# A change to a kernel

A Trainium2 kernel in raw Bass. Each change is traced through the code before it is run; then its result is given, and at the end why.

## The inputs

The reference program's inputs, by name, type and shape:

~~~text
x: float32 [32, 32, 512]
ctx_1024: float32 [32, 257, 512]
mask_Bx1xS2_if1: int32 [32, 1, 257]
L0_xattn_Wq: float32 [512, 512]
L0_xattn_bq: float32 [512]
L0_xattn_Wk: float32 [512, 512]
L0_xattn_bk: float32 [512]
L0_xattn_Wv: float32 [512, 512]
L0_xattn_bv: float32 [512]
L0_xattn_Wo: float32 [512, 512]
L0_xattn_bo: float32 [512]
L0_attn_qkv_weights: float32 [512, 1536]
L0_ffn_q_w: float32 [512, 512]
L0_ffn_q_b: float32 [512]
L0_ffn_k_w: float32 [512, 256]
L0_ffn_k_b: float32 [256]
L0_ffn_v_w: float32 [512, 256]
L0_ffn_v_b: float32 [256]
L0_ffn_o_w: float32 [512, 512]
L0_ffn_o_b: float32 [512]
L0_ffn_router_w: float32 [512, 8]
L0_ffn_router_b: float32 [8]
L0_ffn_w1: float32 [8, 512, 1024]
L0_ffn_b1: float32 [8, 1024]
L0_ffn_w2: float32 [8, 1024, 512]
L0_ffn_b2: float32 [8, 512]
L1_attn_Wq: float32 [2, 128, 512]
L1_attn_Wk: float32 [128, 512]
L1_attn_Wv: float32 [128, 512]
L1_attn_Wo: float32 [512, 256]
L1_ffn_router_w: float32 [8, 512]
L1_ffn_w1: float32 [8, 512, 2048]
L1_ffn_w2: float32 [8, 2048, 512]
~~~

## The kernel

This version passes the check below. Parts that the changes do not touch are left out, as marked.

~~~python
from contextlib import ExitStack
import numpy as np
# ... lines 3 to 8 stand in the diff
ACT = mybir.ActivationFunctionType
X = mybir.AxisListType.X
ds = bass.ds
P = 128
B, S, D = 32, 32, 512
SK = 257
K = D // P
T = B * S // P
NB = P // S
H, DH = 16, 32
G = 4
LAT, KPH = 256, 16
E = 8
ST = 2 * B * S // P + E - 1
F0, F1 = 1024, 2048
HS = 128
EPS = 1e-5
NEG = -1e9
BIG = 3e38
TABLES = {}
_at = 0
for _name, _n in (("ident", P), ("ones", P), ("before", P), ("eye32", 32 * 32), ("eye_tile", T * 32),
                  ("tril", S), ("untril", S), ("cos", HS), ("sin", HS), ("block_causal", P),
                  ("expert_id", E), ("step128", E), ("upto", E * E), ("tile_id", ST)):
    TABLES[_name] = (_at, _n)
    _at += _n
TABLE = _at
def tables():
    p = np.arange(P)
    t = {}
    t["ident"] = np.eye(P)
    t["ones"] = np.ones((P, P))
    t["before"] = p[:, None] < p[None, :]
    t["eye32"] = np.broadcast_to(np.eye(32).reshape(1, -1), (P, 1024))
    t["eye_tile"] = (np.arange(32)[None, None] == NB * np.arange(T)[None, :, None] + (p // S)[:, None, None])
    low = np.tril(np.ones((S, S)))[p % S]
    t["tril"] = low * float(DH) ** -0.5
    t["untril"] = NEG * (1 - low)
    theta = np.float32(10000.0) ** (np.float32(-2.0) * np.arange(0, HS, 2, dtype=np.float32) / np.float32(HS))
    angle = (p % S).astype(np.float32)[:, None] * theta[None]
    t["cos"] = np.repeat(np.cos(angle), 2, axis=1)
    t["sin"] = np.stack([-np.sin(angle), np.sin(angle)], -1)
    t["block_causal"] = np.where((p[:, None] // S == p[None] // S) & (p[None] <= p[:, None]), 0.0, -1e30)
# ... lines 52 to 56 left out
def semaphores(nc, ctx, prefix):
    taken = []
    def give_back():
        nc.clear_and_free_semaphores(taken)
        nc.all_engine_barrier()
    ctx.callback(give_back)
    def sem(name):
        taken.append(nc.alloc_semaphore(prefix + name))
        return taken[-1]
    return sem
class Core:
    def __init__(self, nc, ctx, A):
        self.nc, self.A = nc, A
        self.sb = lambda name, shape, dt=F32: ctx.enter_context(nc.sbuf_tensor(name, shape, dt))
        self.x = self.sb("x", [P, T, D])
# ... lines 72 to 84 stand in the diff
        return self.table[:, a:a + n]
def setup_phase(nc, core):
    with ExitStack() as ctx:
        loaded = ctx.enter_context(nc.semaphore("setup_loaded"))
        cleared = ctx.enter_context(nc.semaphore("setup_cleared"))
        zero_made = ctx.enter_context(nc.semaphore("zero_made"))
        zero = ctx.enter_context(nc.sbuf_tensor("zero", [P, D], F32))
        block = ctx.enter_context(nc.Block())
        @block.vector
        def _(dve):
            dve.memset(zero[:], 0.0).then_inc(zero_made, 1)
        @block.sync
        def _(sp):
            sp.dma_start(core.table[:], core.A["tables"]).then_inc(loaded, 16)
            sp.dma_start(core.x[:], core.A["x"].rearrange("(t p) d -> p t d", p=P)).then_inc(loaded, 16)
# ... lines 100 to 106 stand in the diff
    A = core.A
    x, tab = core.x, core.tab
    with ExitStack() as ctx:
        sb = lambda name, shape, dt=F32: ctx.enter_context(nc.sbuf_tensor("c0_" + name, shape, dt))
        sem = semaphores(nc, ctx, "c0_")
# ... lines 112 to 126 left out
        xT = sb("xT", [P, K, P])
# ... lines 128 to 135 left out
        plast = sb("plast", [P, G, 32])
# ... lines 137 to 143 left out
        O = pb("O", 1)
# ... lines 145 to 149 left out
        cleared = sem("cleared")
# ... lines 151 to 173 left out
        block = ctx.enter_context(nc.Block())
        @block.sync
        def _(sp):
            sp.dma_start(wv[:], A["wv"].rearrange("(k p) n -> p k n", p=P)).then_inc(weights_in, 16)
            sp.dma_start(wq[:], A["wq"].rearrange("(k p) n -> p k n", p=P)).then_inc(weights_in, 16)
            sp.dma_start(wk[:], A["wk"].rearrange("(k p) n -> p k n", p=P)).then_inc(weights_in, 16)
            for r in range(NB):
                sp.dma_start(lastT[:, :, r, :], A["ctx_lastT"]).then_inc(weights_in, 16)
            for t, a in ((bq, "bqT"), (bk, "bkT")):
                sp.dma_start(t[:], A[a]).then_inc(weights_in, 16)
            for t, a in ((bv, "bv"), (bo, "bo")):
                sp.dma_start(t[:], A[a].partition_broadcast(P)).then_inc(weights_in, 16)
            sp.dma_start(wo[:], A["wo"].rearrange("(k p) n -> p k n", p=P)).then_inc(weights_in, 16)
            def loads(j, first):
                if not first:
                    sp.wait_ge(bound_made, j)
                sp.dma_start(maskt[:], A["mask"][ds(j, 1), :].partition_broadcast(P)
                             .rearrange("p a (b k) -> p (a b) k", b=NB)).then_inc(mask_in, 16)
                for b in range(NB):
                    if not first:
                        sp.wait_ge(kv_ready, 24 * j - 24 + 6 * b + 6)
                    sp.dma_start(ctxT[:, b], A["ctxT"][ds(j * NB + b, 1), :, :]
                                 .rearrange("a p n -> p (a n)").rearrange("p (k n) -> p k n", k=K)).then_inc(ctx_in[b], 16)
            loads(0, True)
            with sp.Fori(1, T) as j:
                loads(j, False)
        WEIGHTS = 16 * 12
        @block.gpsimd
        def _(pool):
            pool.memset(mhalf[:], -0.5).then_inc(mhalf_set, 1)
            pool.wait_ge(mhalf_set, 1)
            def rsqrt(j):
                pool.drain()
                pool.wait_ge(var_ready, j + 1)
                pool.tensor_tensor(rstd[:], veps[:], mhalf[:], ALU.pow).then_inc(rstd_ready, 1)
            with pool.Fori(0, T) as j:
                rsqrt(j)
        @block.vector
        def _(dve):
            dve.wait_ge(weights_in, WEIGHTS)
            def norm(j):
# ... lines 215 to 219 left out
                dve.tensor_scalar(veps[:], mv[:, 1:2], EPS, None, ALU.add).then_inc(var_ready, 1)
            def normed(j):
                dve.drain()
                dve.wait_ge(rstd_ready, j + 1)
                dve.tensor_scalar(xn[:], x[:, ds(j, 1), :].rearrange("p a d -> p (a d)"), mv[:, 0:1],
                                  rstd[:, 0:1], ALU.subtract, ALU.mult).then_inc(xn_ready, 1)
            def spread_q(u):
                dve.drain()
                dve.wait_ge(t_ready, u)
                for h in range(NB):
                    rows = slice(S * h, S * h + S)
                    last = dve.tensor_tensor(
# ... lines 232 to 234 left out
                last.then_inc(t_free[0], 1)
            def copy_v(i, p, kt):
                dve.wait_ge(kv_ready, 6 * i + G + kt + 1)
                dve.tensor_tensor(v[:, p, kt, :], KV[:, 1 + kt, :], bv[:], ALU.add).then_inc(v_ready, 1)
            dve.sem_inc(masked, 1)
            dve.sem_inc(o_ready, 1)
            dve.memset(qbd[:], 0.0)
            dve.memset(vlast[:], 0.0).then_inc(cleared, 1)
# ... lines 243 to 245 left out
            for g in range(G):
                rows = slice(S * g, S * g + S)
                last = dve.tensor_tensor(vlast[rows, g, :], O[rows, 0, P * g:P * g + P], bv[rows, P * g:P * g + P], ALU.add)
            last.then_inc(vlast_ready, 1)
# ... lines 250 to 252 left out
            def tile(j, last):
                dve.drain()
                dve.wait_ge(mask_in, 16 * j + 16)
                dve.tensor_scalar(keep[:], maskt[:], 0, BIG, ALU.not_equal, ALU.mult).then_inc(keep_made, 1)
                dve.drain()
                dve.tensor_scalar(bound[:], keep[:], NEG, None, ALU.add).then_inc(bound_made, 1)
                for b in range(NB):
# ... lines 260 to 267 left out
                        dve.drain()
                        dve.tensor_reduce(nmax[:, b % 2, groups], sm[:, b % 2, groups, :], X, ALU.max, negate=True)\
                           .then_inc(max_ready, 1)
                    if b == NB - 1 and not last:
                        spread_q(USES * j + FIRST_USES + Q_USE + 1)
                    dve.drain()
                    dve.wait_ge(exp_done, 2 * i + 2)
                    dve.tensor_tensor(plast[:], tab("eye32").rearrange("p (i n) -> p i n", n=32)[:, ds(i, 1), :].to_broadcast([P, G, 32]),
                                      sm[:, b % 2, :, SK - 1:SK].to_broadcast([P, G, 32]), ALU.mult).then_inc(plast_ready, 1)
                    dve.reciprocal(rinv[:, b % 2, :], rsum[:, b % 2, :])
                    if not (last and b == NB - 1):
                        copy_v(i + 1, (b + 1) % 2, 0)
                        copy_v(i + 1, (b + 1) % 2, 1)
                    if b == 0 and not last:
                        norm(j + 1)
                    if b == 1 and not last:
# ... lines 284 to 288 left out
                    for h in range(NB):
                        rows = slice(S * h, S * h + S)
# ... lines 291 to 295 left out
                dve.wait_ge(t_ready, USES * j + FIRST_USES + use(OUT_USE, last) + 1)
                xt = x[:, ds(j, 1), :].rearrange("p a d -> p (a d)")
                dve.tensor_tensor(xt, xt, TB[:, 1, :], ALU.add).then_inc(t_free[1], 1)
# ... lines 299 to 304 left out
        def _(act):
            act.wait_ge(weights_in, WEIGHTS)
            def copy_k(i, p, g):
                act.wait_ge(kv_ready, 6 * i + g + 1)
                act.activation(kT[:, p, g, :], KV[:, g % 3, 0:SK], ACT.Identity, bias=bk[:, g:g + 1]).then_inc(kT_ready, 1)
            def copy_t(out, u, bank):
                act.wait_ge(t_ready, u)
                act.activation(out, TB[:, bank, 0:out.free_size()], ACT.Copy).then_inc(t_free[bank], 1)
# ... lines 313 to 315 left out
            def tile(j, last):
                for b in range(NB):
                    i = NB * j + b
                    for hf in range(2):
# ... lines 320 to 323 left out
                        for g in range(2 * hf, 2 * hf + 2):
                            op = act.activation(sm[:, b % 2, g, :], sm[:, b % 2, g, :], ACT.Exp,
                                                bias=nmax[:, b % 2, g:g + 1], accum_out=rsum[:, b % 2, g:g + 1])
# ... lines 327 to 339 left out
        def _(pe):
# ... lines 341 to 453 left out
def phase_self0(nc, core):
    A, x, tab = core.A, core.x, core.tab
    with ExitStack() as ctx:
        sb = lambda name, shape, dt=F32: ctx.enter_context(nc.sbuf_tensor("s0_" + name, shape, dt))
        sem = semaphores(nc, ctx, "s0_")
# ... lines 459 to 470 left out
        xn, xT = two("xn", [P, D]), two("xT", [P, K, P])
# ... lines 472 to 496 left out
        block = ctx.enter_context(nc.Block())
# ... lines 498 to 502 left out
        def _(sp):
            for t, a in ((wqkv, "wqkv"), (latw, "lat_w"), (latow, "lat_ow"), (rw, "rw0")):
                sp.dma_start(t[:], A[a].rearrange("(k p) n -> p k n", p=P)).then_inc(weights_in, 16)
            for t, a in ((latb, "lat_b"), (latob, "lat_ob"), (rb, "rb0")):
                sp.dma_start(t[:], A[a].partition_broadcast(P)).then_inc(weights_in, 16)
        @block.gpsimd
        def _(pool):
            pool.memset(mhalf[:], -0.5).then_inc(mhalf_set, 1)
            pool.wait_ge(mhalf_set, 1)
            def rsqrt(n):
                for s in range(2):
                    pool.drain()
                    pool.wait_ge(var_ready[s], n)
                    pool.tensor_tensor(rstd[s][:], veps[s][:], mhalf[:], ALU.pow).then_inc(rstd_ready[s], 1)
            for kept in rows_kept:
                pool.sem_inc(kept, 1)
            with pool.Fori(0, T // 2) as it:
                rsqrt(2 * it + 1)
                rsqrt(2 * it + 2)
                for s in range(2):
                    pool.wait_ge(xn_ready[s], 3 * it + 3)
                    pool.wait_ge(mhalf_set, 1)
                    pool.tensor_copy(core.rows[:, ds(2 * it + s, 1), :].rearrange("p a d -> p (a d)"), xn[s][:])\
                        .then_inc(rows_kept[s], 1)
        @block.vector
        def _(dve):
# ... lines 529 to 573 left out
            with dve.Fori(0, T // 2) as it:
# ... lines 575 to 619 left out
                for s in range(2):
                    dve.drain()
                    dve.wait_ge(at_ready, at_use(it, PV1, s) + 1)
                    for b in range(NB):
                        rows = slice(S * b, S * b + S)
# ... lines 625 to 645 left out
        def _(act):
# ... lines 647 to 654 left out
            with act.Fori(0, T // 2) as it:
# ... lines 656 to 663 left out
                for s in range(2):
                    act.wait_ge(at_ready, at_use(it, SCORE1, s) + 1)
                    for b in range(NB):
                        rows = slice(S * b, S * b + S)
                        op = act.activation(sm[s][rows], AT[rows, b, :].rearrange("p (h k) -> p h k", h=H), ACT.Copy,
                                            scale=float(KPH) ** -0.5)
                    op.then_inc(at_free, 1)
                    act.drain()
                    act.sem_inc(raw_ready[s], 1)
# ... lines 673 to 677 left out
                for s in range(2):
                    act.wait_ge(lshift[s], it + 1)
                    act.activation(lg[s][:], lg[s][:], ACT.Exp, bias=lmax[s][:, 0:1], accum_out=lsum[s][:]).then_inc(lexp[s], 1)
        @block.tensor
        def _(pe):
# ... lines 683 to 697 left out
            def heads(use, lhs, rhs, w):
                pe.wait_ge(at_free, use + 1)
                pe.sem_inc(heads_begun, 1)
                for h in range(H):
                    for b in range(NB):
                        rows = slice(S * b, S * b + S)
# ... lines 704 to 706 left out
            with pe.Fori(0, T // 2) as it:
# ... lines 708 to 744 left out
                for s in range(2):
                    pe.wait_ge(xn_ready[s], 3 * it + 3)
                    transposes(s, it, XT2, xn[s], K)
# ... lines 748 to 759 stand in the diff
        both = sb("both", [P, T, E])
        wsum, winv = sb("wsum", [P, T]), sb("winv", [P, T])
        off = sb("off", [P, T + 1, E])
        over = sb("over", [P, E, E])
        tiles = sb("tiles", [P, E])
        upto, first = sb("upto", [P, E]), sb("first", [P, E])
        pos, posk = sb("pos", [P, T, E]), sb("posk", [P, T, E])
# ... lines 767 to 775 stand in the diff
                dve.max(top[:, t, :], probs[:, t, :])
            dve.drain()
            for t in range(T):
                dve.max_index(idx[:, t, :], top[:, t, :], probs[:, t, :])
# ... lines 780 to 783 left out
            if eps:
                dve.tensor_scalar(wsum[:], wsum[:], eps, None, ALU.add)
                dve.drain()
            dve.reciprocal(winv[:], wsum[:])
            for k in range(2):
# ... lines 789 to 805 stand in the diff
            dve.tensor_tensor(over[:], tab("upto").rearrange("p (a b) -> p a b", a=E),
                              tiles[:].unsqueeze(1).to_broadcast([P, E, E]), ALU.mult)
            dve.drain()
            dve.tensor_reduce(upto[:], over[:], X, ALU.add)
# ... lines 810 to 820 left out
            dve.tensor_tensor(pos[:], pos[:], first[:].unsqueeze(1).to_broadcast([P, T, E]), ALU.add)
            for k in range(2):
                dve.drain()
                dve.tensor_tensor(posk[:], pos[:], pick[:, k], ALU.mult)
# ... lines 825 to 1011 stand in the diff
        sb = lambda name, shape, dt=F32: ctx.enter_context(nc.sbuf_tensor("l1_" + name, shape, dt))
        sem = semaphores(nc, ctx, "l1_")
        sems = lambda name: [sem(f"{name}{s}") for s in range(2)]
        two = lambda name, shape: [sb(f"{name}{s}", shape) for s in range(2)]
# ... lines 1016 to 1022 left out
        xn, xT = two("xn", [P, D]), two("xT", [P, K, P])
# ... lines 1024 to 1038 left out
        r_free = [sems(f"r_free{s}_") for s in range(2)]
# ... lines 1040 to 1047 left out
        block = ctx.enter_context(nc.Block())
        def ready(eng, s, it, n):
            eng.wait_ge(r_ready[s], USES * it + n + 1)
        @block.sync
        def _(sp):
            sp.dma_start(wqkv[:], A["wqkv1"].rearrange("(k p) n -> p k n", p=P)).then_inc(weights_in, 16)
            sp.dma_start(wo[:], A["wo1"].rearrange("(k p) n -> p k n", p=P)).then_inc(weights_in, 16)
            sp.dma_start(rw[:], A["rw1"].rearrange("(k p) n -> p k n", p=P)).then_inc(weights_in, 16)
            sp.dma_start(ctxl[:], A["ctx"].rearrange("b k d -> b (k d)")[:, (SK - 1) * D:SK * D]).then_inc(weights_in, 16)
            def loads(j, first):
                for b in range(NB):
                    if not first:
                        sp.wait_ge(ls_ready, NB * j - NB + b + 1)
                    sp.dma_start(ctxT[:, b], A["ctxT"][ds(j * NB + b, 1), :, :]
                                 .rearrange("a p n -> p (a n)").rearrange("p (k n) -> p k n", k=K)).then_inc(ctxT_in[b], 16)
                for b in range(NB):
                    if not first:
                        sp.wait_ge(lin_used, NB * j - NB + b + 1)
                    sp.dma_start(ctxn[:, b], A["ctx"][ds(j * NB + b, 1), 0:2 * P, :]
                                 .rearrange("a (k p) d -> p (a k) d", p=P)).then_inc(ctxn_in[b], 16)
            loads(0, True)
            with sp.Fori(1, T) as j:
                loads(j, False)
        @block.gpsimd
        def _(pool):
            pool.memset(mhalf[:], -0.5).then_inc(mhalf_set, 1)
            pool.wait_ge(mhalf_set, 1)
            for kept in rows_kept:
                pool.sem_inc(kept, 1)
            with pool.Fori(0, T // 2) as it:
                for k in range(3):
                    for s in range(2):
                        pool.drain()
                        pool.wait_ge(var_ready[s], 3 * it + k + 1)
                        pool.tensor_tensor(rstd[s][:], veps[s][:], mhalf[:], ALU.pow).then_inc(rstd_ready[s], 1)
                for s in range(2):
                    pool.wait_ge(xn_ready[s], 3 * it + 3)
                    pool.wait_ge(mhalf_set, 1)
                    pool.tensor_copy(core.rows[:, ds(2 * it + s, 1), :].rearrange("p a d -> p (a d)"), xn[s][:])\
                        .then_inc(rows_kept[s], 1)
        @block.vector
        def _(dve):
# ... lines 1090 to 1117 left out
                    dve.tensor_scalar(lsl[s][:], tab("eye_tile").rearrange("p (t n) -> p t n", n=32)[:, ds(2 * it + s, 1), :]
                                      .rearrange("p a n -> p (a n)"), ls[s][:, SK - 1:SK], None, ALU.mult).then_inc(lsl_ready[s], 1)
# ... lines 1120 to 1183 left out
        def _(act):
# ... lines 1185 to 1189 left out
            with act.Fori(0, T // 2) as it:
                for s in range(2):
                    copy(s, it, XT0, flat(xT[s]), D)
                for s in range(2):
                    for b in range(NB):
                        rows = slice(S * b, S * b + S)
# ... lines 1196 to 1224 left out
        def _(pe):
# ... lines 1226 to 1240 left out
            with pe.Fori(0, T // 2) as it:
# ... lines 1242 to 1253 left out
                for s in range(2):
# ... lines 1255 to 1258 left out
                    pe.transpose(R[s][LT % 2][0:32, 2 * P:3 * P], lsl[s][:], tab("ident")).then_inc(r_ready[s], 1)
                for s in range(2):
# ... lines 1261 to 1263 left out
                    for b in range(NB):
                        rows = slice(S * b, S * b + S)
# ... lines 1266 to 1271 left out
                    pe.sem_inc(r_ready[s], 1)
# ... lines 1273 to 1308 left out
def build(nc, A, out, stop=5):
    with ExitStack() as ctx:
        core = Core(nc, ctx, A)
        setup_phase(nc, core)
        phase_cross0(nc, core)
# ... lines 1314 to 1328 stand in the diff
        stored = ctx.enter_context(nc.semaphore("stored"))
        block = ctx.enter_context(nc.Block())
        @block.sync
        def _(sp):
            sp.dma_start(out.rearrange("b s d -> (b s) d").rearrange("(t p) d -> p t d", p=P), core.x[:]).then_inc(stored, 16)
            sp.wait_ge(stored, 16)
def layout(**inputs):
# ... lines 1336 to 1338 left out
    ctx = a["ctx_1024"]
    ctxT = ctx.transpose(0, 2, 1)
    heads = lambda w: w.reshape(w.shape[:-1] + (H, DH))[..., :KPH].reshape(w.shape[:-1] + (LAT,))
    d = {
        "tables": tables(),
        "x": c(a["x"].reshape(B * S, D)),
        "ctx": c(ctx),
        "ctxT": c(ctxT.reshape(B, K, P, SK).transpose(0, 2, 1, 3).reshape(B, P, K * SK)),
        "ctx_lastT": c(ctx[:, SK - 1, :].T.reshape(K, P, B).transpose(1, 0, 2)),
        "mask": c(a["mask_Bx1xS2_if1"].reshape(T, NB * SK)),
        "wq": a["L0_xattn_Wq"], "wk": a["L0_xattn_Wk"], "wv": a["L0_xattn_Wv"], "wo": a["L0_xattn_Wo"],
        "bqT": c(a["L0_xattn_bq"].reshape(G, P).T), "bkT": c(a["L0_xattn_bk"].reshape(G, P).T),
        "bv": a["L0_xattn_bv"], "bo": a["L0_xattn_bo"],
        "wqkv": a["L0_attn_qkv_weights"],
        "lat_w": c(np.concatenate([heads(a["L0_ffn_q_w"]), a["L0_ffn_k_w"], a["L0_ffn_v_w"]], axis=1)),
# ... lines 1354 to 1360 stand in the diff
        "w1_1": a["L1_ffn_w1"], "w2_1": a["L1_ffn_w2"],
    }
    return {k: c(v) for k, v in d.items()}
def kernel(**inputs):
# ... lines 1365 to 1368 left out
    A = {k[3:]: nc.dram_tensor(k, v.shape, mybir.dt.from_np(v.dtype), kind="ExternalInput").ap() for k, v in arrays.items()}
# ... lines 1370 to 1373 left out
~~~

## The check

Each version is built for the chip and then run in the instruction-level simulator with its race detector on. The run must end, and the outputs must be finite and agree with the reference within bounds. A version can fail by a data race, a semaphore race, a deadlock, NaN or inf, wrong values, a read of memory that it has not written, or a refusal by the build. The simulator fills memory that was never written with NaN and refuses most reads of bytes that still belong to an earlier tile. The race detector takes semaphore waits and drains, with what follows from them, as order. Queue order serves between TensorE's matmuls and transposes, except in the row-tile case below; on another engine it does not order a compute instruction's write after an earlier compute instruction's read, whatever the distance. It also counts as data races, when nothing orders them, two engines on one PSUM bank and 32-partition quadrant, reads included; two matmuls from different row tiles of one tiling mode into one bank and quadrant; and two Pool instructions in which different Q7 cores both read or both write the same 16 partitions, the cores being counted from each operand's start partition. A wait on an engine's compute instruction covers its earlier compute instructions. Most reads of SBUF or PSUM bytes last written under another tensor's name are refused, padding included.

## Change 1, to the kernel above

~~~diff
--- before.py
+++ after.py
@@ -3,6 +3,7 @@
 import concourse.bass as bass
 from concourse import mybir
 F32 = mybir.dt.float32
+F32R = mybir.dt.float32r
 I32 = mybir.dt.int32
 U32 = mybir.dt.uint32
 ALU = mybir.AluOpType
@@ -72,13 +73,12 @@
         self.rows = self.sb("rows", [P, T, D])
         self.probs = self.sb("probs", [P, T, E])
         self.table = self.sb("table", [P, TABLE])
-        self.come = [ctx.enter_context(nc.semaphore(f"come{t}")) for t in range(T)]
         self.slot = self.sb("slot", [P, 2, T], U32)
         self.gate = self.sb("gate", [P, T, 2])
         self.expert_of = self.sb("expert_of", [1, ST], I32)
         self.tiles_before = self.sb("tiles_before", [1, E], I32)
         dram = lambda name, rows: nc.dram_tensor(name, [rows, D], F32, kind="Internal").ap()
-        self.sent = [dram(f"sent{n}", ST * P) for n in range(2)]
+        self.sent = [dram(f"sent{n}", (ST + 1) * P) for n in range(2)]
         self.back = [dram(f"back{n}", ST * P) for n in range(2)]
     def tab(self, name):
         a, n = TABLES[name]
@@ -100,7 +100,7 @@
             sp.wait_ge(zero_made, 1)
             for sent in core.sent:
                 sp.dma_start(sent.rearrange("(t p) d -> p t d", p=P),
-                             zero[:].unsqueeze(1).to_broadcast([P, ST, D])).then_inc(cleared, 16)
+                             zero[:].unsqueeze(1).to_broadcast([P, ST + 1, D])).then_inc(cleared, 16)
             sp.wait_ge(loaded, 32)
             sp.wait_ge(cleared, 32)
 def phase_cross0(nc, core):
@@ -748,12 +748,18 @@
                 for s in range(2):
                     read(s, it, XT2)
                     product(s, it, ULOG, [xT[s][:, k, :] for k in range(K)], [rw[:, k, :] for k in range(K)], E)
-def phase_route(nc, core, n, eps):
-    tab, probs = core.tab, core.probs
+def phase_mixture(nc, core, n, F, biased, eps, scale):
+    A, tab, probs, x = core.A, core.tab, core.probs, core.x
     TE = T * E
+    NF, NC = F // P, F // 512
+    HALF = 2
+    PIECES = 2 * NC * HALF
+    RING = 4
+    w1d, w2d = A[f"w1_{n}"], A[f"w2_{n}"]
     with ExitStack() as ctx:
-        sb = lambda name, shape, dt=F32: ctx.enter_context(nc.sbuf_tensor(f"r{n}_{name}", shape, dt))
-        sem = semaphores(nc, ctx, f"r{n}_")
+        sb = lambda name, shape, dt=F32: ctx.enter_context(nc.sbuf_tensor(f"x{n}_{name}", shape, dt))
+        sem = semaphores(nc, ctx, f"x{n}_")
+        psum = lambda name, banks: ctx.enter_context(nc.psum_tensor(f"x{n}_{name}", [P, banks, 512], F32))
         top, idx = sb("top", [P, T, E]), sb("idx", [P, T, E], U32)
         idxf = sb("idxf", [P, T, 2])
         pick = sb("pick", [P, 2, T, E])
@@ -767,9 +773,61 @@
         slotf = sb("slotf", [P, 2, T])
         cmp = sb("cmp", [1, ST, E])
         owner = sb("owner", [1, ST])
-        ps = ctx.enter_context(nc.psum_tensor(f"r{n}_ps", [P, 2, 512], F32))
-        picked, counted, slots_ready, sent = sem("picked"), sem("counted"), sem("slots_ready"), sem("sent")
+        if biased:
+            b1 = sb("b1", [P, E, NF])
+            b2 = sb("b2", [E, D])
+            mix = sb("mix", [P, T, E])
+            mixT = sb("mixT", [E, T, P])
+        w1h, w1l = sb("w1h", [P, K, F], F32R), sb("w1l", [P, K, F], F32R)
+        w2h, w2l = sb("w2h", [P, NF, D], F32R), sb("w2l", [P, NF, D], F32R)
+        stage = sb("stage", [P, RING, HALF, 512])
+        xh, xl = sb("xh", [P, K, P], F32R), sb("xl", [P, K, P], F32R)
+        hh, hl = sb("hh", [P, NF, P], F32R), sb("hl", [P, NF, P], F32R)
+        h = [core.rows[:, c, :] for c in range(2)]
+        g = [core.rows[:, 2 + c, :] for c in range(2)]
+        xf, xg, y = (core.rows[:, c, :] for c in (4, 5, 6))
+        RP, HP, TP, XP, YP = psum("RP", 2), psum("HP", 2), psum("TP", 2), psum("XP", 1), psum("YP", 1)
+        picked, counted, routed, sent = sem("picked"), sem("counted"), sem("routed"), sem("sent")
+        bias_in, mixed, mixT_made, mixT_copied, b2_made, b2_added = (
+            sem(a) for a in ("bias_in", "mixed", "mixT_made", "mixT_copied", "b2_made", "b2_added"))
+        piece_in = [sem(f"piece_in{r}") for r in range(RING)]
+        split = sem("split")
+        rows_in, xT_made, xh_made, xl_made = sem("rows_in"), sem("xT_made"), sem("xh_made"), sem("xl_made")
+        xf_made = sem("xf_made")
+        h_made = sem("h_made")
+        h_copied, hT_made, g_made, hh_made, hl_made = (sem(a) for a in ("h_copied", "hT_made", "g_made", "hh_made", "hl_made"))
+        y_part = sem("y_part")
+        y_copied, y_stored = sem("y_copied"), sem("y_stored")
+        come = [sem(f"come{r}") for r in range(2 * RING)]
+        weighed = sem("weighed")
         block = ctx.enter_context(nc.Block())
+        def peel(eng, step):
+            step(0, True, False)
+            with eng.Fori(1, ST - 1) as m:
+                step(m, False, False)
+            step(ST - 1, False, True)
+        def piece(q):
+            chunk = q // HALF % NC
+            half = q % HALF * (4 // HALF)
+            return q < NC * HALF, chunk, half
+        @block.sync
+        def _(sp):
+            if biased:
+                sp.dma_start(b1[:], A["b1T"]).then_inc(bias_in, 16)
+                sp.dma_start(b2[:], A["b2_0"]).then_inc(bias_in, 16)
+            def loads(e, first):
+                for q in range(PIECES):
+                    if not (first and q < RING):
+                        sp.wait_ge(split, PIECES * e + q - RING + 1)
+                    is_w1, c, k = piece(q)
+                    if is_w1:
+                        src = w1d[ds(e, 1)].rearrange("a (k p) f -> p (a k) f", p=P)[:, k:k + 2, 512 * c:512 * c + 512]
+                    else:
+                        src = w2d[ds(e, 1)].rearrange("a (k p) d -> p (a k) d", p=P)[:, 4 * c + k:4 * c + k + 2, :]
+                    sp.dma_start(stage[:, q % RING], src).then_inc(piece_in[q % RING], 16)
+            loads(0, True)
+            with sp.Fori(1, E) as e:
+                loads(e, False)
         @block.vector
         def _(dve):
             for t in range(T):
@@ -789,17 +847,20 @@
                 dve.tensor_tensor(pick[:, k], tab("expert_id").unsqueeze(1).to_broadcast([P, T, E]),
                                   idxf[:, :, k:k + 1].to_broadcast([P, T, E]), ALU.is_equal)
             dve.drain()
+            dve.tensor_tensor(both[:], pick[:, 0], pick[:, 1], ALU.add).then_inc(picked, 1)
             dve.tensor_tensor(core.gate[:], top[:, :, 0:2], winv[:].unsqueeze(2).to_broadcast([P, T, 2]), ALU.mult)
-            dve.tensor_tensor(both[:], pick[:, 0], pick[:, 1], ALU.add).then_inc(picked, 1)
+            if scale != 1.0:
+                dve.drain()
+                dve.tensor_scalar(core.gate[:], core.gate[:], scale, None, ALU.mult)
             dve.memset(off[:, 0, :], 0.0)
             dve.wait_ge(counted, 1)
             for t in range(T):
                 dve.drain()
-                dve.tensor_tensor(off[:, t + 1, :], off[:, t, :], ps[:, 1, E * t:E * t + E], ALU.add)
+                dve.tensor_tensor(off[:, t + 1, :], off[:, t, :], RP[:, 1, E * t:E * t + E], ALU.add)
             dve.drain()
             dve.tensor_tensor(over[:], off[:, T, :].unsqueeze(2).to_broadcast([P, E, E]),
                               tab("step128").unsqueeze(1).to_broadcast([P, E, E]), ALU.is_gt)
-            dve.tensor_tensor(pos[:], off[:, 0:T, :], ps[:, 0, 0:TE].rearrange("p (t e) -> p t e", e=E), ALU.add)
+            dve.tensor_tensor(pos[:], off[:, 0:T, :], RP[:, 0, 0:TE].rearrange("p (t e) -> p t e", e=E), ALU.add)
             dve.drain()
             dve.tensor_reduce(tiles[:], over[:], X, ALU.add)
             dve.drain()
@@ -825,187 +886,191 @@
                 dve.drain()
                 dve.tensor_reduce(slotf[:, k, :], posk[:], X, ALU.add)
             dve.drain()
-            dve.tensor_copy(core.slot[:], slotf[:]).then_inc(slots_ready, 1)
-        @block.tensor
-        def _(pe):
-            pe.wait_ge(picked, 1)
-            m = both[:].rearrange("p t e -> p (t e)")
-            pe.matmul(ps[:, 0, 0:TE], tab("before"), m, start=True, stop=True)
-            pe.matmul(ps[:, 1, 0:TE], tab("ones"), m, start=True, stop=True).then_inc(counted, 1)
+            dve.tensor_copy(core.slot[:], slotf[:]).then_inc(routed, 1)
+            if biased:
+                for k in range(2):
+                    dve.tensor_tensor(pick[:, k], pick[:, k], core.gate[:, :, k:k + 1].to_broadcast([P, T, E]), ALU.mult)
+                dve.drain()
+                dve.tensor_tensor(mix[:], pick[:, 0], pick[:, 1], ALU.add).then_inc(mixed, 1)
+                for c in range(2):
+                    dve.wait_ge(mixT_made, c + 1)
+                    dve.tensor_copy(mixT[:, 4 * c:4 * c + 4, :].rearrange("p t n -> p (t n)"), TP[0:E, c, :]).then_inc(mixT_copied, 1)
+                for t in range(T):
+                    dve.drain()
+                    dve.wait_ge(b2_made, t + 1)
+                    dve.tensor_tensor(x[:, t, :], x[:, t, :], RP[:, t % 2, :], ALU.add).then_inc(b2_added, 1)
+            def splits(e, first):
+                if not first:
+                    before = dve.value_load(core.tiles_before[0:1, ds(e, 1)], min_val=0, max_val=ST)
+                for q in range(PIECES):
+                    is_w1, c, k = piece(q)
+                    if is_w1:
+                        high, low = (w[:, k:k + 2, 512 * c:512 * c + 512] for w in (w1h, w1l))
+                    else:
+                        high, low = (w[:, 4 * c + k:4 * c + k + 2, :] for w in (w2h, w2l))
+                    dve.wait_ge(piece_in[q % RING], 16 * (PIECES // RING) * e + 16 * (q // RING) + 16)
+                    if not first and q % HALF == 0:
+                        dve.wait_ge(h_made if is_w1 else y_part, before * NC + (c + 1))
+                    dve.tensor_copy(high, stage[:, q % RING])
+                    dve.drain()
+                    dve.tensor_tensor(low, stage[:, q % RING], high.bitcast(F32), ALU.subtract).then_inc(split, 1)
+            splits(0, True)
+            with dve.Fori(1, E) as e:
+                splits(e, False)
+            for t in range(T):
+                for k in range(2):
+                    r = (2 * t + k) % (2 * RING)
+                    dve.drain()
+                    dve.wait_ge(come[r], 16 * ((2 * t + k) // (2 * RING)) + 16)
+                    dve.scalar_tensor_tensor(x[:, t, :], stage[:, r // 2, r % 2, :], core.gate[:, t, k:k + 1], x[:, t, :],
+                                             ALU.mult, ALU.add).then_inc(weighed, 1)
         @block.gpsimd
         def _(pool):
-            pool.wait_ge(slots_ready, 1)
+            pool.wait_ge(routed, 1)
             for t in range(T):
                 for k in range(2):
                     pool.indirect_dma_start(core.sent[n], bass.IndirectOffsetOnAxis(ap=core.slot[:, k, t:t + 1], axis=0),
                                             core.rows[:, t, :], None).then_inc(sent, 16)
-            pool.wait_ge(sent, 16 * 2 * T)
-def phase_experts(nc, core, n, F, biased):
-    A, tab = core.A, core.tab
-    NF, NC = F // P, F // 512
-    w1d, w2d = A[f"w1_{n}"], A[f"w2_{n}"]
-    with ExitStack() as ctx:
-        sb = lambda name, shape, dt=F32: ctx.enter_context(nc.sbuf_tensor(f"e{n}_{name}", shape, dt))
-        sem = semaphores(nc, ctx, f"e{n}_")
-        w1, w2 = sb("w1", [P, 2, K, F]), sb("w2", [P, 2, NF, D])
-        if biased:
-            b1, b2 = sb("b1", [P, 2, F]), sb("b2", [P, 2, D])
-        xg, xT = sb("xg", [P, D]), sb("xT", [P, K, P])
-        h, hT = sb("h", [P, F]), sb("hT", [P, NF, P])
-        y = sb("y", [P, D])
-        HP = ctx.enter_context(nc.psum_tensor(f"e{n}_HP", [P, 4, 512], F32))
-        TP = ctx.enter_context(nc.psum_tensor(f"e{n}_TP", [P, 2, 512], F32))
-        XP = ctx.enter_context(nc.psum_tensor(f"e{n}_XP", [P, 512], F32))
-        YP = ctx.enter_context(nc.psum_tensor(f"e{n}_YP", [P, 512], F32))
-        w_in = sem("w_in")
-        rows_in, xT_made, xT_copied = sem("rows_in"), sem("xT_made"), sem("xT_copied")
-        h_made, h_read, act_done = sem("h_made"), sem("h_read"), sem("act_done")
-        hT_made, hT_copied = sem("hT_made"), [sem("hT_copied0"), sem("hT_copied1")]
-        y_made, y_stored = sem("y_made"), sem("y_stored")
-        y_copied = sem("y_copied")
-        PER = 16 * (4 if biased else 2)
-        block = ctx.enter_context(nc.Block())
-        def parity(eng, m):
-            e = eng.value_load(core.expert_of[0:1, ds(m, 1)], min_val=0, max_val=E - 1)
-            return e, e & 1
-        def peel(eng, step):
-            step(0, True, False)
-            with eng.Fori(1, ST - 1) as m:
-                step(m, False, False)
-            step(ST - 1, False, True)
-        @block.sync
-        def _(sp):
-            def load(e):
-                sp.dma_start(w1[:, e % 2], w1d[e].rearrange("(k p) f -> p k f", p=P)).then_inc(w_in, 16)
-                sp.dma_start(w2[:, e % 2], w2d[e].rearrange("(k p) d -> p k d", p=P)).then_inc(w_in, 16)
-                if biased:
-                    sp.dma_start(b1[:, e % 2], A["b1_0"][e:e + 1, :].partition_broadcast(P).rearrange("p a f -> p (a f)")).then_inc(w_in, 16)
-                    sp.dma_start(b2[:, e % 2], A["b2_0"][e:e + 1, :].partition_broadcast(P).rearrange("p a f -> p (a f)")).then_inc(w_in, 16)
-            load(0)
-            for e in range(1, E):
-                sp.wait_ge(w_in, PER * e)
-                if e >= 2:
-                    before = sp.value_load(core.tiles_before[0:1, e - 1:e], min_val=0, max_val=ST)
-                    sp.wait_ge(y_copied, before + 1)
-                load(e)
-        @block.gpsimd
-        def _(pool):
-            def store(m):
-                pool.wait_ge(y_copied, m + 2)
-                pool.dma_start(core.back[n][ds(m * P, P), :], y[:]).then_inc(y_stored, 16)
-            def fetch(m):
-                pool.wait_ge(xT_made, m)
-                pool.dma_start(xg[:], core.sent[n][ds(m * P, P), :]).then_inc(rows_in, 16)
-            pool.dma_start(xg[:], core.sent[n][0:P, :]).then_inc(rows_in, 16)
-            fetch(1)
-            with pool.Fori(2, ST) as m:
-                fetch(m)
-                store(m - 2)
-            store(ST - 2)
-            store(ST - 1)
+            def low_x(m):
+                pool.wait_ge(xh_made, m + 1)
+                pool.tensor_tensor(xl[:].rearrange("p k n -> p (k n)"), xf, xh[:].rearrange("p k n -> p (k n)").bitcast(F32),
+                                   ALU.subtract).then_inc(xl_made, 1)
+            low_x(0)
+            def step(m, first, last):
+                for c in range(NC):
+                    pool.wait_ge(hh_made, NC * m + c + 1)
+                    pool.tensor_tensor(hl[:, 4 * c:4 * c + 4, :].rearrange("p k n -> p (k n)"), g[c % 2],
+                                       hh[:, 4 * c:4 * c + 4, :].rearrange("p k n -> p (k n)").bitcast(F32), ALU.subtract)\
+                        .then_inc(hl_made, 1)
+                    if c == NC - 2 and not last:
+                        low_x(m + 1)
+            peel(pool, step)
             pool.wait_ge(y_stored, 16 * ST)
-        @block.vector
-        def _(dve):
-            dve.memset(y[:], 0.0).then_inc(y_copied, 1)
-            def step(m, first, last):
-                dve.drain()
-                if biased:
-                    _, p = parity(dve, m)
-                    for c in range(NC):
-                        dve.wait_ge(h_made, NC * m + c + 1)
-                        dve.tensor_tensor(h[:, 512 * c:512 * c + 512].unsqueeze(1), HP[:, c, :].unsqueeze(1),
-                                          b1[:, ds(p, 1), 512 * c:512 * c + 512], ALU.add).then_inc(h_read, 1)
-                for c in range(1, NC, 2):
-                    dve.wait_ge(hT_made, NC * m + c + 1)
-                    dve.tensor_copy(hT[:, 4 * c:4 * c + 4, :].rearrange("p a n -> p (a n)"), TP[:, 1, :]).then_inc(hT_copied[1], 1)
-                dve.drain()
-                if not first:
-                    dve.wait_ge(y_stored, 16 * m)
-                dve.wait_ge(y_made, m + 1)
-                if biased:
-                    dve.tensor_tensor(y[:].unsqueeze(1), YP[:].unsqueeze(1), b2[:, ds(p, 1), :], ALU.add).then_inc(y_copied, 1)
-                else:
-                    dve.tensor_copy(y[:], YP[:]).then_inc(y_copied, 1)
-            peel(dve, step)
+            pool.wait_ge(split, PIECES * E)
+            for i in range(2 * T):
+                r = i % (2 * RING)
+                if i >= 2 * RING:
+                    pool.wait_ge(weighed, i - 2 * RING + 1)
+                pool.indirect_dma_start(stage[:, r // 2, r % 2, :], None, core.back[n],
+                                        bass.IndirectOffsetOnAxis(ap=core.slot[:, i % 2, i // 2:i // 2 + 1], axis=0)).then_inc(come[r], 16)
         @block.scalar
         def _(act):
-            def copy_xT(m):
+            def fetch(m):
+                act.dma_start(xg, core.sent[n][ds(m * P, P), :]).then_inc(rows_in, 16)
+            def split_x(m):
                 act.wait_ge(xT_made, m + 1)
-                act.activation(xT[:].rearrange("p k n -> p (k n)"), XP[:], ACT.Copy).then_inc(xT_copied, 1)
-            copy_xT(0)
+                act.activation(xf, XP[:, 0, :], ACT.Copy).then_inc(xf_made, 1)
+                act.wait_ge(xf_made, m + 1)
+                act.activation(xh[:].rearrange("p k n -> p (k n)"), xf, ACT.Copy).then_inc(xh_made, 1)
+            act.wait_ge(sent, 16 * 2 * T)
+            if biased:
+                act.wait_ge(bias_in, 32)
+            act.sem_inc(y_copied, 1)
+            fetch(0)
+            split_x(0)
+            fetch(1)
             def step(m, first, last):
-                for c in range(NC):
-                    act.wait_ge(h_read if biased else h_made, NC * m + c + 1)
-                    act.activation(h[:, 512 * c:512 * c + 512], h[:, 512 * c:512 * c + 512] if biased else HP[:, c, :], ACT.Gelu)\
-                       .then_inc(act_done, 1)
-                    if c % 2:
-                        act.wait_ge(hT_made, NC * m + c)
-                        act.activation(hT[:, 4 * c - 4:4 * c, :].rearrange("p a n -> p (a n)"), TP[:, 0, :], ACT.Copy)\
-                           .then_inc(hT_copied[0], 1)
+                if biased:
+                    e = act.value_load(core.expert_of[0:1, ds(m, 1)], min_val=0, max_val=E - 1)
+                def copy_h(c):
+                    act.wait_ge(h_made, NC * m + c + 1 + NC)
+                    act.activation(h[c % 2], HP[:, c % 2, :], ACT.Copy).then_inc(h_copied, 1)
+                def gelu(c):
+                    act.wait_ge(hT_made, NC * m + c + 1)
+                    if not (first and c < 2):
+                        act.wait_ge(hl_made, NC * m + c - 1)
+                    if biased:
+                        for k in range(4):
+                            op = act.activation(g[c % 2][:, P * k:P * k + P], TP[:, c % 2, P * k:P * k + P], ACT.Gelu,
+                                                bias=b1[:, ds(e, 1), 4 * c + k:4 * c + k + 1].rearrange("p a b -> p (a b)"))
+                    else:
+                        op = act.activation(g[c % 2], TP[:, c % 2, :], ACT.Gelu)
+                    op.then_inc(g_made, 1)
+                    act.wait_ge(g_made, NC * m + c + 1)
+                    act.activation(hh[:, 4 * c:4 * c + 4, :].rearrange("p k n -> p (k n)"), g[c % 2], ACT.Copy).then_inc(hh_made, 1)
+                copy_h(0)
+                for c in range(1, NC):
+                    copy_h(c)
+                    gelu(c - 1)
                 if not last:
-                    copy_xT(m + 1)
+                    split_x(m + 1)
+                gelu(NC - 1)
+                if not last:
+                    act.wait_ge(xT_made, m + 2)
+                    fetch(m + 2) if isinstance(m, int) else fetch(m + 2)
+                if not first:
+                    act.wait_ge(y_stored, 16 * m)
+                act.wait_ge(y_part, NC * m + 2 * NC)
+                act.activation(y, YP[:, 0, :], ACT.Copy).then_inc(y_copied, 1)
+                act.wait_ge(y_copied, m + 2)
+                act.dma_start(core.back[n][ds(m * P, P), :], y).then_inc(y_stored, 16)
             peel(act, step)
+            act.wait_ge(y_stored, 16 * ST)
+            act.wait_ge(rows_in, 16 * (ST + 1))
         @block.tensor
         def _(pe):
+            def passes(out, xs, ws, first, last):
+                (a, b), (c, d) = xs, ws
+                pe.matmul(out, a, d, start=first, stop=False)
+                pe.matmul(out, b, c, start=False, stop=False)
+                return pe.matmul(out, a, c, start=False, stop=last)
+            pe.wait_ge(picked, 1)
+            flat = both[:].rearrange("p t e -> p (t e)")
+            pe.matmul(RP[:, 0, 0:TE], tab("before"), flat, start=True, stop=True)
+            pe.matmul(RP[:, 1, 0:TE], tab("ones"), flat, start=True, stop=True).then_inc(counted, 1)
+            pe.sem_inc(h_made, NC)
+            pe.sem_inc(y_part, NC)
+            if biased:
+                pe.wait_ge(mixed, 1)
+                pe.wait_ge(bias_in, 32)
+                for c in range(2):
+                    for t in range(4):
+                        op = pe.transpose(TP[0:E, c, P * t:P * t + P], mix[:, 4 * c + t, :], tab("ident"))
+                    op.then_inc(mixT_made, 1)
+                pe.wait_ge(mixT_copied, 2)
+                for t in range(T):
+                    if t >= 2:
+                        pe.wait_ge(b2_added, t - 1)
+                    pe.matmul(RP[:, t % 2, :], mixT[:, t, :], b2[:], start=True, stop=True).then_inc(b2_made, 1)
             def rows_T(m):
                 pe.wait_ge(rows_in, 16 * m + 16)
                 for k in range(K):
-                    op = pe.transpose(XP[:, P * k:P * k + P], xg[:, P * k:P * k + P], tab("ident"))
+                    op = pe.transpose(XP[:, 0, P * k:P * k + P], xg[:, P * k:P * k + P], tab("ident"))
                 op.then_inc(xT_made, 1)
-            def hidden(m, p, c, first):
-                if not first:
-                    pe.wait_ge(h_read if biased else act_done, NC * m - NC + c + 1)
+            def hidden(m, e, c, first):
+                pe.wait_ge(split, e * PIECES + HALF * (c + 1))
+                if not (first and c < 2):
+                    pe.wait_ge(h_copied, NC * m + c - 1)
                 for k in range(K):
-                    op = pe.matmul(HP[:, c, :], xT[:, k, :], w1[:, ds(p, 1), k, 512 * c:512 * c + 512],
-                                   start=(k == 0), stop=(k == K - 1))
+                    cols = slice(512 * c, 512 * c + 512)
+                    op = passes(HP[:, c % 2, :], (xh[:, k, :], xl[:, k, :]), (w1h[:, k, cols], w1l[:, k, cols]), k == 0, k == K - 1)
                 op.then_inc(h_made, 1)
             def hidden_T(m, c, first):
-                pe.wait_ge(act_done, NC * m + c + 1)
+                pe.wait_ge(h_copied, NC * m + c + 1)
                 if not (first and c < 2):
-                    pe.wait_ge(hT_copied[c % 2], NC // 2 * m + c // 2)
+                    pe.wait_ge(g_made, NC * m + c - 1)
                 for k in range(4):
-                    op = pe.transpose(TP[:, c % 2, P * k:P * k + P], h[:, 512 * c + P * k:512 * c + P * k + P], tab("ident"))
+                    op = pe.transpose(TP[:, c % 2, P * k:P * k + P], h[c % 2][:, P * k:P * k + P], tab("ident"))
                 op.then_inc(hT_made, 1)
             def step(m, first, last):
-                e, p = parity(pe, m)
-                pe.wait_ge(w_in, e * PER + PER)
-                pe.wait_ge(xT_copied, m + 1)
-                hidden(m, p, 0, first)
+                e = pe.value_load(core.expert_of[0:1, ds(m, 1)], min_val=0, max_val=E - 1)
+                pe.wait_ge(xl_made, m + 1)
+                hidden(m, e, 0, first)
                 for c in range(1, NC):
-                    hidden(m, p, c, first)
+                    hidden(m, e, c, first)
                     hidden_T(m, c - 1, first)
                 if not last:
                     rows_T(m + 1)
                 hidden_T(m, NC - 1, first)
                 pe.wait_ge(y_copied, m + 1)
                 for c in range(NC):
-                    pe.wait_ge(hT_copied[c % 2], NC // 2 * m + c // 2 + 1)
+                    pe.wait_ge(split, e * PIECES + HALF * (NC + c + 1))
+                    pe.wait_ge(hl_made, NC * m + c + 1)
                     for k in range(4 * c, 4 * c + 4):
-                        op = pe.matmul(YP[:], hT[:, k, :], w2[:, ds(p, 1), k, :], start=(k == 0), stop=(k == NF - 1))
-                op.then_inc(y_made, 1)
+                        op = passes(YP[:, 0, :], (hh[:, k, :], hl[:, k, :]), (w2h[:, k, :], w2l[:, k, :]), k == 0, k == NF - 1)
+                    op.then_inc(y_part, 1)
             rows_T(0)
             peel(pe, step)
-def phase_combine(nc, core, n, scale):
-    with ExitStack() as ctx:
-        got = ctx.enter_context(nc.sbuf_tensor(f"m{n}_got", [P, T, 2, D], F32))
-        come = core.come
-        block = ctx.enter_context(nc.Block())
-        @block.gpsimd
-        def _(pool):
-            for t in range(T):
-                for k in range(2):
-                    pool.indirect_dma_start(got[:, t, k, :], None, core.back[n],
-                                            bass.IndirectOffsetOnAxis(ap=core.slot[:, k, t:t + 1], axis=0)).then_inc(come[t], 16)
-        @block.vector
-        def _(dve):
-            if scale != 1.0:
-                dve.tensor_scalar(core.gate[:], core.gate[:], scale, None, ALU.mult)
-            for t in range(T):
-                for k in range(2):
-                    dve.drain()
-                    dve.wait_ge(come[t], 32 * n + 32)
-                    dve.scalar_tensor_tensor(core.x[:, t, :], got[:, t, k, :], core.gate[:, t, k:k + 1], core.x[:, t, :],
-                                             ALU.mult, ALU.add)
 def phase_layer1(nc, core):
     A, x, tab = core.A, core.x, core.tab
     with ExitStack() as ctx:
@@ -1314,15 +1379,11 @@
         if stop >= 1:
             phase_self0(nc, core)
         if stop >= 2:
-            phase_route(nc, core, 0, 1e-8)
-            phase_experts(nc, core, 0, F0, True)
-            phase_combine(nc, core, 0, 0.3)
+            phase_mixture(nc, core, 0, F0, True, 1e-8, 0.3)
         if stop >= 3:
             phase_layer1(nc, core)
         if stop >= 5:
-            phase_route(nc, core, 1, 0.0)
-            phase_experts(nc, core, 1, F1, False)
-            phase_combine(nc, core, 1, 1.0)
+            phase_mixture(nc, core, 1, F1, False, 0.0, 1.0)
         finish(nc, core, out)
 def finish(nc, core, out):
     with ExitStack() as ctx:
@@ -1354,7 +1415,7 @@
         "lat_b": c(np.concatenate([heads(a["L0_ffn_q_b"]), a["L0_ffn_k_b"], a["L0_ffn_v_b"]])),
         "lat_ow": c(a["L0_ffn_o_w"][:LAT]), "lat_ob": a["L0_ffn_o_b"],
         "rw0": a["L0_ffn_router_w"], "rb0": a["L0_ffn_router_b"],
-        "w1_0": a["L0_ffn_w1"], "b1_0": a["L0_ffn_b1"], "w2_0": a["L0_ffn_w2"], "b2_0": a["L0_ffn_b2"],
+        "w1_0": a["L0_ffn_w1"], "b1T": c(a["L0_ffn_b1"].reshape(E, F0 // P, P).transpose(2, 0, 1)), "w2_0": a["L0_ffn_w2"], "b2_0": a["L0_ffn_b2"],
         "wqkv1": c(np.concatenate([a["L1_attn_Wq"].reshape(2 * HS, D), a["L1_attn_Wk"], a["L1_attn_Wv"]], axis=0).T),
         "wo1": c(a["L1_attn_Wo"].T),
         "rw1": c(a["L1_ffn_router_w"].T),
~~~

### Trace

1. The diff in order.
   - F32R is added.
   - `core.come` goes, and `sent` grows to 24 tiles, with the zero fill to match.
   - `phase_route`, `phase_experts` and `phase_combine` become one `phase_mixture`: new SBUF tiles, five PSUM tensors, a four-slot weight ring, DVE high/low splits, and Pool low parts.
   - ACT now does fetch, gelu and store; PE does three-pass matmuls; the gathers land in `stage`.
   - `build` calls the new phase twice, and `layout` supplies `b1T`.

2. `sent` bounds. ST = 16 + 7 = 23. `fetch(0)` and `fetch(1)` come first, then steps 0..21 fetch 2..23. Tile 23 is rows 2944..3071 of a 3072-row tensor, zeroed by the `ST + 1` broadcast. The total is 24 fetches, equal to `16 * (ST + 1)`. This is in bounds and written.

3. Weight ring, n=1: NC = 4, PIECES = 16. Load q=4 at e=0 waits `split` >= 1, which is piece 0 finished. At e=1, q=0 it waits 16 - 4 + 1 = 13, which is piece 12, the last holder of slot 0. DVE waits `piece_in[0]` at 16*4*1 + 16 = 80, the fifth load. At e=7, q=15 the load waits 124 and DVE waits 512 on slot 3. Each slot has one load in flight, so the shared-semaphore warning about DMA counts is met.

4. Can DVE overwrite weights still in use? It waits `before * NC + (c + 1)` on `h_made`, preloaded with NC. Tile before-1, chunk c brings that count to NC + NC*(before-1) + c + 1, the same number. With before = 0 the preload of 4 meets c + 1 <= 4. `y_part` behaves alike for w2. PE waits `split` at e*16 + 2(c+1) for w1 and e*16 + 2(4+c+1) for w2, matching piece order. An expert without tiles only lets the splits run on. No cycle appears.

5. Activation buffers in `core.rows`. ACT waits `sent` >= 256 before anything overwrites rows. `copy_h(c)` follows `gelu(c-2)`, which waited for the transpose reading that h half. `gelu(c)` waits `hl_made` at NC*m + c - 1, so Pool has read chunk c-2, and Pool had itself waited for `hh_made`. PE waits `h_copied` before reusing an HP bank and `g_made` before reusing a TP bank. For m=1, c=0, n=1 those are 3 and 3, meaning chunk 2 of tile 0, the last user of bank 0. For m=22, c=3 both are 90, again the chunk two earlier. These reuses are ordered.

6. x path. `fetch(m+2)` waits `xT_made` >= m+2, so the transposes of tile m+1 are finished with `xg`. `split_x(m+1)` comes after `copy_h(NC-1)`, whose `h_made` wait covers all PE reads of `xh`. PE had waited `xl_made`, so Pool's read of `xf` is past too. `rows_T(m+1)` overwrites XP only after that same wait.

7. Output path. The YP start waits `y_copied` >= m+1, with one initial increment. ACT waits `y_part` at NC*m + 2*NC, then stores after `y_copied` >= m+2, and the next copy waits for `y_stored`. For m=22 these are 96, 24 and 352. `hh` is next written after the `y_part` wait, so YP reads are closed. PSUM is 2+2+2+1+1 = 8 banks, exactly full.

8. Bias path. `mix` is transposed into TP[0:8] and copied before TP is reused. RP banks alternate, with `b2_added` >= t-1 before bank t % 2 is rewritten. `b1T` gives one [P,1] bias per 128 features, right for transposed gelu. `b2` is weighted by the scaled gates, so it enters once.

9. Gathers. Pool waits `y_stored` 368 and `split` PIECES*E before writing `stage`. The gather with i=8 waits `weighed` >= 1, and i=15 waits 8. `come[r]` is waited at 16, then at 32. Every slot is free before reuse and full before its read.

10. Value loads. PE reads `expert_of` after `rows_T(0)`, whose `rows_in` follows `sent`, `routed` and DVE's table work. ACT follows `sent`. The table-writing lines themselves are left out; the printed chain orders everything before `slot`.

11. F32R. `high` is written as F32R and the remainder is subtracted with a bitcast. The Trainium skill does not say how float32r is rounded, so precision cannot be settled from print. The three products form the usual split product, and stepping k with start only at k=0 gives one group per bank.

12. Space at n=1, bytes per partition.
   - `w1h`, `w1l`, `w2h`, `w2l`: 4 × 32768 = 131072.
   - `stage`: 4*2*512*4 = 16384. `xh` + `xl`: 4096. `hh` + `hl`: 16384. Running total 167936.
   - Routing tiles: top 256, idx 256, idxf 64, pick 512, both 256, wsum + winv 64, off 288, over 256, tiles + upto + first 96, pos + posk 512, slotf 64, cmp 736, owner 92. Sum 3452; the phase needs 171388.
   - Core: x + rows 32768, probs 256. The table has 384+1024+256+64+256+128+80+23 = 2215 columns = 8860 bytes. slot 64, gate 64, expert_of 92, tiles_before 32. Sum 42136.
   - Together 171388 + 42136 = 213524.

13. The Trainium skill's SBUF page gives 224 KiB active minus a 16 KiB descriptor scratch, about 208 KiB: 229376 - 16384 = 212992. The need exceeds that by 532 bytes before any padding. Could an alias or an early release help? The core tensors live through the whole build, and all mixture tiles are entered on one stack before the block. The [1, n] tiles still take their bytes on every partition. The old expert phase needed 131072 + 2048*2 + 8192*2 + 2048 = 153600, with core 195736, so it fitted; its routing tiles sat in a separate context. Line 1365 onward, where the builder object is made, is left out, so a smaller scratch cannot be excluded.

14. Weighing. The synchronization of ring, activations, PSUM and gathers closes everywhere printed. The one finding is the n=1 allocation at 213524 bytes against 212992, met at build time on every schedule. The forecast is a refusal for lack of SBUF. The doubt is the hidden scratch size. If the space is there, the riskiest access is DVE's overwrite of `w1h`, which `before * NC + (c + 1)` closes.

Verdict before the run: the build refuses it (chance of passing: 40 in 100).

### Result

The version was refused by the build.

~~~text
AssertionError: ran out of SBUF while allocating tensor x1_hl (dt.float32r[128, 16, 128]); need 8192B, have 7488B (base=221856, top=229344)
  line 1432, in kernel: build(nc, A, out)
  line 1386, in build: phase_mixture(nc, core, 1, F1, False, 0.0, 1.0)
  line 785, in phase_mixture: hh, hl = sb("hh", [P, NF, P], F32R), sb("hl", [P, NF, P], F32R)
  line 760, in <lambda>: sb = lambda name, shape, dt=F32: ctx.enter_context(nc.sbuf_tensor(f"x{n}_{name}", shape, dt))
~~~

## Trying a fix

Steps 12 and 13 found the overrun. Tensor `x1_hl` needs 8192 bytes and 7488 are left, so 704 must go. Of the routing tiles, `over` and `posk` can use dead `top`, and `pos` can use `both` after `counted`: 768 bytes, without another wait.

~~~diff
--- before.py
+++ after.py
@@ -767,8 +767,8 @@
         wsum, winv = sb("wsum", [P, T]), sb("winv", [P, T])
         off = sb("off", [P, T + 1, E])
-        over = sb("over", [P, E, E])
+        over = top
         tiles = sb("tiles", [P, E])
         upto, first = sb("upto", [P, E]), sb("first", [P, E])
-        pos, posk = sb("pos", [P, T, E]), sb("posk", [P, T, E])
+        pos, posk = both, top
         slotf = sb("slotf", [P, 2, T])
         cmp = sb("cmp", [1, ST, E])
~~~

Three 256-byte tiles vanish, so `x1_hl` finds 8256 bytes and nothing in SBUF follows it. T equals E, so the shapes agree. Drains separate the gate's read of `top` from its reuse, and `counted` covers both matmuls that read `both`. A left-out routing line could still read an old value, though this is unlikely. The larger risk is a fault in the float32r passes or the loop synchronization that the refusal hid. Chance of passing: 74 in 100.

The patched version passed the check.

The run confirms that 768 bytes close the 704-byte shortfall and that no second fault shows in the check; the patched version was not run on a chip. The patch cures the fault, adds no wait and gives up only separate storage. Neither changed line alone frees enough: `over` gives 256 bytes, `pos` and `posk` 512. That `top` and `both` are dead by then rests partly on left-out lines, which the pass supports. Moving `cmp`, 736 bytes, would also have sufficed.

## Why change 1 failed

The deciding rule is the allocator's limit: all tiles entered on one stack and the lasting `Core` tensors must fit together in each partition. It roughly agrees with the SBUF page of the Trainium skill, 224 KiB less 16 KiB of scratch. Before the change, routing, experts and combine had separate contexts, so their tiles were never live together. The new phase holds the 3452 bytes of routing tiles beside the expert tiles and adds the 16384 bytes of `stage`, while the other expert tiles give back only 2048 net (`xg`, `h` and `y` move to `core.rows`, `xl` and `hl` come): 153600 bytes become 171388.

On a chip. The build refuses this version, so no program exists and nothing reaches a chip.

The trace in hindsight. The forecast was right. Steps 12 and 13 decided it. The message implies 221856 + 8192 - 16384 = 213664 bytes if the base includes the 16384-byte scratch, 140 more than the raw sum. Rounding each tile up to 32 bytes would likely explain 12 of those; the other 128 are not accounted for by printed lines. Top is also 32 below 229376, so the shortfall is 532 + 140 + 32 = 704 where the raw sum gave 532. The doubt in step 13 about a smaller hidden scratch is settled: the space was not there. Step 4 takes the meaning of `tiles_before`, and step 10 the table writes, from left-out lines. The passing run of the patched version supports the synchronization findings in the simulator, and its outputs kept within the bounds that step 11 left open.

To carry over. When phases with separate contexts are merged into one stack, or tiles are added to one, add up in bytes every tile now live together, for the call with the largest F, with the lasting core tensors and tables, and compare with 224 KiB less the 16 KiB scratch.
